# A change to a kernel

A Trainium2 kernel in raw Bass. Each change is traced through the code before it is run; then its result is given, and at the end why.

## The inputs

The reference program's inputs, by name, type and shape:

~~~text
x: float32 [16, 128, 256]
ctx_2048: float32 [16, 128, 256]
mask_BxSxS2_ff0: float32 [16, 128, 128]
g_xattn: float32 [4]
g_ffn: float32 [4]
L0_xattn_Wq: float32 [512, 256]
L0_xattn_Wk: float32 [256, 64]
L0_xattn_Wv: float32 [256, 64]
L0_xattn_Wsk: float32 [256, 64]
L0_xattn_Wsv: float32 [256, 64]
L0_xattn_Wo: float32 [256, 256]
L0_ffn_router_w: float32 [8, 256]
L0_ffn_w1: float32 [8, 256, 128]
L0_ffn_w2: float32 [8, 256, 128]
L0_ffn_w3: float32 [8, 128, 256]
L1_xattn_gamma: float32 []
L1_ffn_gate_w: float32 [8, 256]
L1_ffn_expert_w: float32 [8, 256, 256]
L1_ffn_expert_b: float32 [8, 256]
L2_xattn_wq: float32 [256, 256]
L2_xattn_bq: float32 [256]
L2_xattn_wk: float32 [256, 256]
L2_xattn_bk: float32 [256]
L2_xattn_wv: float32 [256, 256]
L2_xattn_bv: float32 [256]
L2_xattn_wo: float32 [256, 256]
L2_xattn_bo: float32 [256]
L2_ffn_factors: float32 [8, 256, 256]
L2_ffn_bias: float32 [256]
L3_ffn_w12: float32 [8, 256, 256]
L3_ffn_w3: float32 [8, 256, 128]
L3_ffn_router_w: float32 [8, 256]
L3_ffn_expert_bias: float32 [8]
L3_ffn_sw1: float32 [1024, 256]
L3_ffn_sw2: float32 [1024, 256]
L3_ffn_sw3: float32 [256, 1024]
~~~

## The kernel

This version passes the check below. Parts that the changes do not touch are left out, as marked.

~~~python
import numpy as np
from contextlib import ExitStack
import concourse.bass as bass
from concourse import mybir
F32 = mybir.dt.float32
BF16 = mybir.dt.bfloat16
F32R = mybir.dt.float32r
U32 = mybir.dt.uint32
I32 = mybir.dt.int32
ALU = mybir.AluOpType
ACT = mybir.ActivationFunctionType
AX = mybir.AxisListType
NB = 16
T = 128
C = 256
NC = C // 128
# ... lines 17 to 40 left out
    def __init__(self, sem, per, credit=0, base=0):
        self.sem, self.per, self.credit = sem, per, base + credit
        self.given = credit
    def at(self, item, k):
        return item * self.per + (k + self.credit)
def bass_program(nc, a, out, n_stages=8):
    ctx = ExitStack()
    with ctx:
# ... lines 49 to 55 left out
        def bank(n, k=1):
            return psum[:, 512 * n:512 * (n + k)]
# ... lines 58 to 66 left out
        x_done = Flag(sem("x_done"), 1)
# ... lines 68 to 93 left out
        ctxT = sb("ctxT", [128, 2, NC, T])
        q_f_at = here()
        q_f = sb("q_f", [128, 2, C])
        kv_f = sb("kv_f", [128, 2, 2, 128])
# ... lines 98 to 180 left out
        msk = q_f[:].rearrange("p s (w t) -> p s w t", w=2)
# ... lines 182 to 186 left out
        fsum = kv_f[:].rearrange("p s c k -> p (s c k)").rearrange("p (c n) -> p c n", c=NC)
# ... lines 188 to 191 left out
        def over(at, name, shape, dt=F32):
# ... lines 193 to 196 left out
        xnTh = over(q_f_at, "xnTh", [128, 2, NC, 2 * T], F32R)
# ... lines 198 to 281 left out
        xs = nc.dram_tensor("xs", (TOP_E * REGION + TOP_E * T, C), F32, kind="Internal").ap()
        ys = nc.dram_tensor("ys", (N_TILES * T, C), F32, kind="Internal").ap()
        eb_in, eb_out, eb_loaded = sem("eb_in"), sem("eb_out"), sem("eb_loaded")
        eb_split = Flag(sem("eb_split"), 5, 1)
        factors = PT[:, 2048:6144]
        fsum_ready = sem("fsum_ready")
        escr = nc.dram_tensor("escr", (3, TOP_E * C), BF16, kind="Internal").ap()
        kscr = nc.dram_tensor("kscr", (NB, 3, 128, C), BF16, kind="Internal").ap()
        qscr = nc.dram_tensor("qscr", (2, 3, 128, C), BF16, kind="Internal").ap()
        ends = {}
        w1_high, w1_low, w3_high, w3_low = sem("w1_high"), sem("w1_low"), sem("w3_high"), sem("w3_low")
        w_loaded = {k: sem(f"w_loaded{k}") for k in (1, 3, 4, 5)}
        prep_w = Flag(sem("prep_w"), 0)
        f = {}
        shared = {}
        def stage_flags(s, names, n_items=NB):
            for n, per, credit in names:
                count = NB // 2 if n[-1] in "01" else NB if (n, per, credit) in LN else n_items
                if (n, credit) not in shared:
                    shared[n, credit] = [sem(n + (f"_{credit}" if credit else "")), 0]
                entry = shared[n, credit]
                f[s, n] = Flag(entry[0], per, credit, entry[1])
                entry[1] += per * count
        given = set()
        def give(eng, keys):
            for key in keys:
                fl = f.get(key)
                if fl and fl.given and (key[1], fl.given) not in given:
                    given.add((key[1], fl.given))
                    eng.sem_inc(fl.sem, fl.given)
        LN = [("stats", 1, 0), ("mv", 1, 0), ("veps", 1, 0), ("rstd", 1, 0), ("xn", 1, 0)]
        stage_flags(0, [
            ("ctx_loaded0", 16, 0), ("ctx_loaded1", 16, 0),
            ("stats", 1, 0), ("mv", 1, 0), ("veps", 1, 0), ("rstd", 1, 0), ("xn", 1, 0), ("xnT_psum", 1, 0), ("xnT", 1, 0),
            ("qkv_psum", 1, 0), ("qkv", 2, 0), ("qparts", 4, 0), ("kparts", 4, 0), ("placed", len(VALUE_ROWS), 0),
            ("kT_psum", 1, 0), ("qT_psum", 2, 0), ("qkT", 3, 0),
            ("sq", 5, 0), ("mx", 5, 0), ("mparts", 4, 0), ("mxT_psum", 1, 0), ("mxT", 1, 0),
            ("st", 4, 0), ("p", 4, 0), ("pv", 1, 0), ("pvc", 1, 0), ("pvT", 1, 0), ("rden", 1, 0), ("on", 1, 0), ("oT_psum", 1, 0), ("oT", 1, 0), ("y", 1, 0)])
        UP_RING, DISTANCE = 4, 3
        def ff_flags(s):
            names = LN + [("xnT_psum", 1, 0), ("xnT", 1, 0), ("y", {3: 4, 5: 1, 7: 8}[s], 4 if s == 7 else 0),
                          ("acc", {3: 17, 5: 1, 7: 1}[s], {3: 8, 5: 2, 7: 2}[s])]
            if s == 5:
                names += [("bias", 4, 0)]
            else:
                names += [("lg_psum", 1, 0), ("lg", 1, 1), ("xnTh", 1, 0), ("xnTl", 1, 0)]
            if s == 3:
                names += [("route", 7, 0), ("tanh", 1, 0), ("mparts", 4, 0), ("mxT_psum", 1, 0), ("mxT", 1, 0), ("pv", 1, 0)]
            if s == 7:
                names += [(n, 8, 0) for n in ("hh", "hl", "up", "silu")] + [("h", 8, UP_RING)]
            stage_flags(s, names, NB // 2)
        STEPS_R = 13
        def per_tile(name, per=1):
            return Flag(sem(name), per)
        fr_stats, fr_mv, fr_rstd, fr_xn = per_tile("fr_stats"), per_tile("fr_mv"), per_tile("fr_rstd", 3), per_tile("fr_xn")
        fr_xT_psum, fr_xT, fr_lg_psum, fr_lg = per_tile("fr_xT_psum"), per_tile("fr_xT"), per_tile("fr_lg_psum"), per_tile("fr_lg")
        route = per_tile("fr_route", STEPS_R)
        th_ready, place_psum = per_tile("th_ready"), per_tile("place_psum")
        count_psum, table_ready, zeroed = sem("count_psum"), sem("table_ready"), sem("zeroed")
        scattered = [sem(f"scattered{k}") for k in range(4)]
        gathered = [sem(f"gathered{k}") for k in range(4)]
        combined, summed, weighed = per_tile("combined"), per_tile("summed"), per_tile("weighed", 2)
        xt_in = [sem(f"xt_in{k}") for k in range(8)]
        y_out = [sem(f"y_out{k}") for k in range(3)]
        R7 = Flag(route.sem, 18, 0, STEPS_R * (NB // 2))
        th7, place7 = Flag(th_ready.sem, 1, 0, NB // 2), Flag(place_psum.sem, 1, 0, NB // 2)
        r7_stats, r7_mv, r7_rstd, r7_xn = (Flag(fl.sem, n, 0, NB * fl.per) for fl, n in ((fr_stats, 2), (fr_mv, 2), (fr_rstd, 4), (fr_xn, 2)))
        r7_xT_psum, r7_xT, r7_lg_psum, r7_lg = (Flag(fl.sem, 1, 0, NB) for fl in (fr_xT_psum, fr_xT, fr_lg_psum, fr_lg))
        combined7, summed7 = Flag(combined.sem, 1, 0, NB), Flag(summed.sem, 1, 0, NB)
        tile_flags = ["xT_psum", "xT", "xTl", "up", "silu", "uh", "qT_psum", "hh", "hl", "pvT", "pvc"]
        stage_flags(1, [(n, 1, 0) for n in tile_flags], N_TILES)
        tile_flags7 = ["xT_psum", "xT", "qT_psum", "q_psum", "k_psum", "pvc", "pvT", "mxT_psum", "oT", "oT_psum", "on"]
        stage_flags(2, LN + [("parts", 4, 0), ("q_stored0", 16, 0), ("q_stored1", 16, 0), ("v_loaded0", 16, 0), ("v_loaded1", 16, 0), ("v", 1, 0),
                             ("sq", 4, 0), ("mx", 4, 0), ("mparts", 4, 0), ("mxT_psum", 1, 0), ("mxT", 2, 0), ("st", 4, 0), ("p", 4, 0),
                             ("pv", 1, 0), ("rden", 1, 0), ("on", 1, 0)])
        sel2_in = sem("sel2_in")
        k_in2, q_in2 = ([sem(f"{n}_in2_{u}") for u in range(3)] for n in "kq")
        ff_flags(3)
        stage_flags(4, LN + [("ctx_loaded0", 16, 0), ("ctx_loaded1", 16, 0), ("msk_loaded0", 32, 0), ("msk_loaded1", 32, 0), ("msk", 2, 0), ("quant", 6, 0), ("xT_psum", 1, 0), ("xT", 1, 0), ("q_psum", 1, 0), ("k_psum", 1, 0),
                             ("qdve", 3, 0), ("k", 2, 0), ("qT_psum", 1, 0), ("qT", 1, 0), ("sq", 1, 0), ("mx", 2, 0), ("mparts", 4, 0),
# ... lines 362 to 368 stand in the diff
            def __init__(self, st, base, names, weights, buffers):
                self.st, self.base = st, base
                (self.t_psum, self.t_high, self.t_low, self.u_psum, self.u_silu, self.u_h, self.h_psum, self.h_high, self.h_low,
                 self.d_psum, self.d_out) = (f[st, n] for n in names)
                self.wh, self.wl = weights
                self.xt, self.xTh, self.xTl, self.silt, self.ht, self.hTh, self.hTl, self.yt = buffers
            def loaded(self, j):
                return 16 * (j // 8 + 1 + (self.base and (N_TILES - j % 8 + 7) // 8))
            def stored(self, n):
                return 16 * (n + self.base * (N_TILES // 3))
        L1 = TileLoop(1, 0, tile_flags, (w1h, w1l), (xt, xTh, xTl, silt, ht, hTh1, hTl1, yt))
        L7 = TileLoop(8, 1, tile_flags7, (w7h, w7l), (xt7, xTh7, xTl7, silt7, ht7, hTh7, hTl7, yt7))
        ends[0] = (x_done.sem, NB)
        ends[1] = (L1.d_out.sem, L1.d_out.at(N_TILES, 0))
        for s in (3, 5, 7):
            fl = f[s, "acc"]
            ends[s] = (fl.sem, fl.at(NB // 2, 0))
        for n, s in enumerate((2, 4, 6)):
            ends[s] = (x_done.sem, NB * (n + 2))
        block = ctx.enter_context(nc.Block())
        def plain(eng):
            eng.sem_inc(waited, 1)
        def s0_sp_first(sp):
            for b in range(2):
                sp.dma_start(ctxT[:, b], a["ctxT"][:, b]).then_inc(f[0, f"ctx_loaded{b}"].sem, 16)
        def s0_sp(sp):
            F = lambda n: f[0, n]
            def load(b, s):
                sp.dma_start(ctxT[:, s], a["ctxT"][:, b]).then_inc(F(f"ctx_loaded{s}").sem, 16)
            def clear(q):
                if q > 0:
                    sp.wait_ge(zeroed, 16 * q)
                else:
                    sp.wait_ge(zero_ready, 2)
                if q < NB:
                    rows = xs[0:TOP_E * REGION].rearrange("(e q p) d -> q p e d", e=TOP_E, p=T)[q]
                else:
                    rows = xs[TOP_E * REGION:].rearrange("(e p) d -> p e d", p=T)
                sp.dma_start(rows, qpad[:, 0:8].rearrange("p h w -> p (h w)").unsqueeze(1).to_broadcast([T, TOP_E, C])).then_inc(zeroed, 16)
            def weights(k):
                m = 10240 // W13_PIECES
                sp.dma_start(arena[:, m * k:m * (k + 1)], a["w13"][:, m * k:m * (k + 1)]).then_inc(w_loaded[1], 16)
            for n in range(NB - 2):
                sp.wait_ge(F("qkv_psum").sem, F("qkv_psum").at(n, 1))
                load(n + 2, n % 2)
                if n >= 1:
                    clear(n - 1)
                if n % 3 == 2:
                    weights(n // 3)
            for q in range(NB - 3, NB + 1):
                clear(q)
        def front_stats(dve, t):
            sl = 2 + t % 2
            dve.wait_ge(x_done.sem, t + 1)
            if t >= 2:
                dve.wait_ge(fr_xn.sem, fr_xn.at(t - 2, 1))
            nc.vector.bn_stats(stats[:, sl], x[:, t]).then_inc(fr_stats.sem, 1)
            dve.wait_ge(fr_stats.sem, fr_stats.at(t, 1))
            nc.vector.bn_aggr(mv[:, sl], stats[:, sl]).then_inc(fr_mv.sem, 1)
        def front_rstd(pool, t):
            sl = 2 + t % 2
            P = nc.gpsimd
            pool.wait_ge(fr_mv.sem, fr_mv.at(t, 1))
            P.tensor_scalar(veps[:, sl], mv[:, sl, 1:2], EPS_LN, None, ALU.add).then_inc(fr_rstd.sem, 1)
            pool.wait_ge(fr_rstd.sem, fr_rstd.at(t, 1))
            P.tensor_tensor(rstd[:, sl], veps[:, sl], minus_half[:], ALU.pow).then_inc(fr_rstd.sem, 1)
            pool.wait_ge(fr_rstd.sem, fr_rstd.at(t, 2))
            P.tensor_scalar(nmr[:, t % 2], mv[:, sl, 0:1], rstd[:, sl], -1.0, ALU.mult, ALU.mult).then_inc(fr_rstd.sem, 1)
        def front_apply(act, t):
            sl = 2 + t % 2
            act.wait_ge(fr_rstd.sem, fr_rstd.at(t, 3))
            if t >= 4:
                act.wait_ge(scattered[t % 4], 32 * (t // 4))
            nc.scalar.activation(xn1[:, t % 4], x[:, t], ACT.Identity, scale=rstd[:, sl], bias=nmr[:, t % 2]).then_inc(fr_xn.sem, 1)
        def front_transpose(pe, t):
            pe.wait_ge(fr_xn.sem, fr_xn.at(t, 1))
            if t >= 1:
                pe.wait_ge(fr_lg.sem, fr_lg.at(t - 1, 1))
            if t >= 2:
                pe.wait_ge(route.sem, route.at(t // 2 - 1, 8))
# ... lines 449 to 679 left out
        def s0_dve(dve):
# ... lines 681 to 687 left out
            def q_view(s):
                return q_f[:, s].rearrange("p (h d) -> p h d", d=D0)
# ... lines 690 to 789 left out
        def s0_act(act):
# ... lines 791 to 800 left out
            def body(i, s, half_i):
# ... lines 802 to 838 left out
                if among(m):
                    wait("qkv_psum", m, 1)
                    A.activation(q_f[:, s], bank(0)[:, 128:384], ACT.Copy, scale=float(D0) ** -0.5).then_inc(F("qkv").sem, 1)
                    if among(b):
                        wait("placed", b, len(VALUE_ROWS))
                    A.copy(kv_f[:, s], bank(0).rearrange("p (c k) -> p c k", c=4)[:, 0:4:3, :]).then_inc(F("qkv").sem, 1)
            s0_turns(act, body)
        def s0_pe(pe):
# ... lines 847 to 859 left out
            def project(m, s, turn):
                wait(f"ctx_loaded{s}", turn, 16)
# ... lines 862 to 864 left out
                for c in range(NC):
                    t = MM(bank(0)[:, 0:384], ctxT[:, s, c], w0c[:, c], start=False, stop=(c == NC - 1), skip_group_check=True)
# ... lines 867 to 1006 left out
        def s0_pool(pool):
# ... lines 1008 to 1013 left out
            def k_split(n, s):
                kf = kv_f[:, s, :, 0:64].rearrange("p c (h d) -> p c h d", d=D0)
# ... lines 1016 to 1029 left out
            def place_values(b, s):
# ... lines 1031 to 1033 left out
                for k, (r0, c, blk, tiles) in enumerate(VALUE_ROWS):
                    if k:
                        wait("placed", b, k)
                    src = kv_f[32 * blk:32 * blk + 32, s, c, 64:128].rearrange("p (h d) -> p h d", d=D0)
# ... lines 1038 to 1157 left out
                nc.scalar.copy(xnTh[:, s], bank(0).rearrange("p (c t) -> p c t", c=NC)).then_inc(F("xnTh").sem, 1)
# ... lines 1159 to 1228 left out
            dve.wait_ge(F("xnTh").sem, F("xnTh").at(b, 1))
# ... lines 1230 to 1338 left out
            pe.wait_ge(F("xnTh").sem, F("xnTh").at(n, 1))
# ... lines 1340 to 1614 left out
        def tiles_sp(sp, L):
            def load(j):
                if j < N_TILES:
                    sl = j % 8
                    if j >= 8:
                        sp.wait_ge(L.t_psum.sem, L.t_psum.at(j - 8, 1))
                    row = sp.value_load(table[0:1, 0, j:j + 1], min_val=0, max_val=TOP_E * REGION + (TOP_E - 1) * T)
                    sp.dma_start(L.xt[:, sl], xs[bass.ds(row, T)]).then_inc(xt_in[sl], 16)
# ... lines 1623 to 1628 left out
            for j in range(6):
                load(j)
            if L.st == 1:
                sp.dma_start(wq_n, a["w4n"].rearrange("p (w o c) -> p w o c", w=2, o=2)).then_inc(w_loaded[4], 16)
            for j in range(N_TILES):
                load(j + 6)
# ... lines 1635 to 2164 left out
        def s4_sp(sp):
            F = lambda n: f[4, n]
            def load(b, s):
                sp.dma_start(ctxT[:, s], a["ctxT"][:, b]).then_inc(F(f"ctx_loaded{s}").sem, 16)
                sp.dma_start(msk[:, s, 0], a["mask"][:, b]).then_inc(F(f"msk_loaded{s}").sem, 16)
                sp.dma_start(msk[:, s, 1], a["maskT"][:, b]).then_inc(F(f"msk_loaded{s}").sem, 16)
            load(0, 0)
            load(1, 1)
            with sp.Fori(0, NB // 2 - 1) as i:
                for u in range(2):
# ... lines 2175 to 2177 left out
                    load(i * 2 + (u + 2), u)
# ... lines 2179 to 2376 left out
        def s4_pe(pe):
# ... lines 2378 to 2386 left out
            def project_values(b, s, turn):
                wait(f"ctx_loaded{s}", turn, 16)
                for c in range(2):
                    MM(bank(1)[:, C:2 * C], ctxT[:, s, c], wvT[:, c], start=(c == 0), stop=(c == 1))
            def project_keys(s):
                for g in range(2):
                    for c in range(2):
                        t = MM(bank(2)[:, 128 * g:128 * (g + 1)], wkT[:, c, g], ctxT[:, s, c], start=(c == 0), stop=(c == 1))
# ... lines 2395 to 2414 left out
                    plain(pe)
                for r in range(4):
                    wait("p", p, r // 2 + 1)
                    for g in range(4):
                        t = MM(bank(3)[32 * g:32 * (g + 1), 128 * r:128 * (r + 1)], v4[:, s, 4 * g + r], ptv[:, r, g],
                               start=(r == 0), stop=(r == 3), skip_group_check=True)
                t.then_inc(F("pv").sem, 1)
            def transpose_values(p):
                wait("pvc", p, 1)
                plain(pe)
                for r in range(4):
                    t = nc.tensor.transpose(bank(3)[:, 128 * r:128 * (r + 1)], bc_sb[:, 128 * r:128 * (r + 1)], ident[:])
                t.then_inc(F("pvT").sem, 1)
            def transpose_o(p):
                wait("oquant", p, 6)
                for c in range(2):
                    t = nc.tensor.transpose(bank(3).bitcast(BF16)[:, 512 + 128 * c:512 + 128 * (c + 1)], qo[:, 128 * c:128 * (c + 1)], identb[:])
                t.then_inc(F("oT_psum").sem, 1)
            def output(p):
                wait("oT", p, 1)
                for c in range(2):
                    t = MM(bank(3)[:, 0:C], qoT[:, c], qwT[:, 1, c], start=(c == 0), stop=(c == 1))
                t.then_inc(F("y").sem, 1)
            def first():
                transpose_x(0)
                project_values(0, 0, 0)
                project_keys(0)
                project(0)
                transpose_q(0)
            def body(pp, p, b, n, m, s, turn):
                if n is not None:
                    project_values(n, 1 - s, turn + s)
                wait("msk", b, 2)
                wait("p", b, -1)
                add_mask(s, 0, 0)
                if pp is not None:
                    transpose_o(pp)
                wait("p", b, 0)
                add_mask(s, 0, 1)
                if pp is not None:
                    output(pp)
                wait("k", b, 2)
                wait("qT", b, 1)
                for g in range(4):
                    for r in range(4):
                        t = MM(bank(4 + r)[:, 128 * g:128 * (g + 1)], qT4[32 * r:32 * r + 32, s, g], kT4[32 * r:32 * r + 32, s, g // 2], start=False, stop=True, skip_group_check=True)
                t.then_inc(F("sq").sem, 1)
                if p is not None:
                    values(p, 1 - s)
                if n is not None:
                    transpose_x(n)
                    project_keys(1 - s)
                    project(n)
                for k in range(2):
                    wait("mx", b, k + 1)
                    add_mask(s, 1, k)
                wait("mparts", b, 4)
                plain(pe)
                nc.tensor.transpose(bank(0).bitcast(BF16)[0:48, 0:128], mxp4[:].rearrange("p r h -> p (r h)"), identb[:]).then_inc(F("mxT_psum").sem, 1)
                if p is not None:
                    transpose_values(p)
                wait("mxT", b, 1)
                for r in range(4):
                    for g in range(4):
                        MM(bank(4 + r)[:, 128 * g:128 * (g + 1)], sel4[:, 4 * r + g], mxq4[:], start=False, stop=False, skip_group_check=True)
                if n is not None:
                    transpose_q(n)
                for g in range(4):
                    for r in range(4):
                        t = MM(bank(4 + r)[:, 128 * g:128 * (g + 1)], kT4[32 * r:32 * r + 32, s, g // 2], qT4[32 * r:32 * r + 32, s, g], start=False, stop=True, skip_group_check=True)
                t.then_inc(F("st").sem, 1)
            def last():
                if n_stages > 5:
                    ff_front_pe(5, pe, 0, 0)
                transpose_o(NB - 2)
                output(NB - 2)
                values(NB - 1, 1)
                transpose_values(NB - 1)
                transpose_o(NB - 1)
                output(NB - 1)
# ... lines 2495 to 2500 stand in the diff
            return f[6, RAW_SLOTS[b % 4]]
# ... lines 2502 to 2508 stand in the diff
                sp.dma_start(w7_raw[b % 4], a["w7"][:, b * W7C:(b + 1) * W7C]).then_inc(raw_in(b).sem, 16)
            for b in range(2):
                load(b)
                load_rows(b)
# ... lines 2513 to 2529 stand in the diff
            def apply(b):
                ln_apply(6, dve, b, b % 2, xn[:, b % 2, 0])
            for b in range(2):
                ln_stats(6, dve, b, None, b)
            apply(0)
            ln_stats(6, dve, 2, None, 0)
            apply(1)
            for b in range(NB):
                if b < NB - 2:
                    dve.wait_ge(F("s_psum").sem, F("s_psum").at(b, 1))
                    apply(b + 2)
                if b < NB - 3:
                    ln_stats(6, dve, b + 3, None, (b + 3) % 2)
                if n_stages > 7 and b == NB - 2:
                    pair_apply(dve, 0)
                w = slice(b * W7C, (b + 1) * W7C)
                dve.wait_ge(F("w7_high").sem, F("w7_high").at(b, 1))
                nc.vector.tensor_tensor(w7l[:, w], w7_raw[b % 4], w7h[:, w].bitcast(F32), ALU.subtract).then_inc(F("w7_low").sem, 1)
                dve.wait_ge(F("y").sem, F("y").at(b, 1))
                nc.vector.scalar_tensor_tensor(x[:, b], bank(4 + b % 2)[:, 0:C], gates[:, 3:4], x[:, b], ALU.mult, ALU.add).then_inc(x_done.sem, 1)
                if n_stages > 7 and b == NB - 3:
                    dve.wait_ge(x_done.sem, 3 * NB + 2)
                    pair_stats(dve, 0)
        def s6_act(act):
            F = lambda n: f[6, n]
            for b in range(NB):
                act.wait_ge(F("s_psum").sem, F("s_psum").at(b, 1))
                nc.scalar.activation(sgm[:, b % 2], bank(2 + b % 2).rearrange("p (n m) -> p n m", n=2), ACT.Sigmoid, scale=float(T) ** -0.5).then_inc(F("s").sem, 1)
                act.wait_ge(raw_in(b).sem, raw_in(b).at(b // 4, 16))
                nc.scalar.copy(w7h[:, b * W7C:(b + 1) * W7C], w7_raw[b % 4]).then_inc(F("w7_high").sem, 1)
        def s6_pe(pe):
            F = lambda n: f[6, n]
            MM = nc.tensor.matmul
            def scores(b):
                pe.wait_ge(F("xn").sem, F("xn").at(b, 1))
                pe.wait_ge(rows_in(b).sem, rows_in(b).at(b // 4, 16))
                for n in range(2):
                    t = MM(bank(2 + b % 2)[:, C * n:C * (n + 1)], xn[:, b % 2, 0, 128 * n:128 * (n + 1)], ctx_rows[b % 4], start=True, stop=True)
                t.then_inc(F("s_psum").sem, 1)
            scores(0)
            for b in range(NB):
                if b + 1 < NB:
# ... lines 2572 to 2582 stand in the diff
        c_in = [sem("c_in0"), sem("c_in1")]
        c_parts = Flag(sem("c_parts"), 4)
        c_out = [sem("c_out0"), sem("c_out1")]
        def ctx_split(pool, fetch):
            def one(b, u, turn):
                first = isinstance(b, int) and b < 2
                last = isinstance(b, int) and b >= NB - 2
                pool.wait_ge(c_in[u], turn * 16 + 16)
                plain(pool)
                if not first:
                    pool.wait_ge(c_out[u], turn * 16)
                split3(nc.gpsimd, pool, cnat[:, u], lambda n: cparts[:, u, n], cres[:], c_parts, b)
                pool.wait_ge(c_parts.sem, c_parts.at(b, 4))
                pool.dma_start(kscr[b].rearrange("r p n -> p r n"), cparts[:, u]).then_inc(c_out[u], 16)
                if not last:
                    fetch(b + 2, u)
            return one
        @block.sync
        def _(sp):
            sp.dma_start(x[:, 0:2], a["x"][:, 0:2]).then_inc(loaded_x[0], 16)
            for t, name in ((w0x, "w0x"), (w0c, "w0c")):
                sp.dma_start(t, a[name]).then_inc(loaded_c, 16)
            s0_sp_first(sp)
            sp.wait_ge(loaded_c, LOADS_0)
            sp.dma_start(ext0[:, 0:2400], a["ext0"].bitcast(BF16)).then_inc(loaded_s0, 16)
            sp.dma_start(w0o, a["w0o"]).then_inc(loaded_s0, 16)
            sp.dma_start(x[:, 2:NB], a["x"][:, 2:NB]).then_inc(loaded_x[1], 16)
            sp.dma_start(tri[:], a["tri"].bitcast(BF16)).then_inc(loaded_route, 16)
            for t, name in ((steer, "steer"), (wr, "wr"), (iota8, "iota8")):
                sp.dma_start(t[:], a[name]).then_inc(loaded_route, 16)
            for t, name in ((sbias, "sbias"), (bkc, "bkc"), (fb, "fb")):
                sp.dma_start(t[:], a[name]).then_inc(loaded_later, 16)
            sp.dma_start(rows4[:, 0:3], a["rows4"]).then_inc(loaded_later, 16)
            sp.dma_start(eb_n[:], a["eb"]).then_inc(eb_in, 16)
            s0_sp(sp)
            if n_stages > 1:
                tiles_sp(sp, L1)
            if n_stages > 2:
                s2_sp(sp)
                sp.dma_start(wkT, a["wkT"]).then_inc(w_loaded[3], 16)
                sp.dma_start(wvT, a["wvT"]).then_inc(w_loaded[3], 16)
                sp.dma_start(sel4, a["sel4"].bitcast(BF16)).then_inc(w_loaded[3], 16)
            if n_stages > 3:
                stage_over(sp, 3)
                sp.dma_start(factors, a["w5"]).then_inc(w_loaded[5], 16)
            if n_stages > 4:
                stage_over(sp, 4)
                s4_sp(sp)
                stage_over(sp, 5)
            if n_stages > 6:
                s6_sp(sp)
            if n_stages > 7:
                tiles_sp(sp, L7)
            done = sem("stored")
            for q in range(4):
                if n_stages == 8:
                    sp.wait_ge(f[7, "acc"].sem, f[7, "acc"].at(2 * q + 2, 0))
                    sp.wait_ge(combined7.sem, combined7.at(4 * q + 3, 1))
                else:
                    sp.wait_ge(*ends[n_stages - 1])
                sp.dma_start(out[:, 4 * q:4 * q + 4], x[:, 4 * q:4 * q + 4]).then_inc(done, 16)
            sp.wait_ge(done, 64)
        @block.scalar
        def _(act):
            for t, name in ((ident, "ident"), (gates, "gates")):
                act.dma_start(t[:], a[name]).then_inc(loaded_c, 16)
            for t, name in ((q_const, "q_const"), (k_const, "k_const"), (ohq0, "ohq0")):
                act.dma_start(t[:], a[name].bitcast(BF16)).then_inc(loaded_c, 16)
            act.dma_start(mxp0[:].rearrange("p q e r -> p (q e r)"), a["mxp0"].bitcast(BF16)).then_inc(loaded_c, 16)
            act.wait_ge(loaded_c, LOADS_0)
            A = nc.scalar
            A.activation(gates[:, 0:8], gates[:, 0:8], ACT.Tanh).then_inc(gates_ready, 1)
            for s in range(2):
                A.copy(q_parts[:, s, :, 48:64], q_const[:].rearrange("p (h r) -> p h r", h=H0))
                A.copy(k_parts[:, s, :, :, 48:64], k_const[:].rearrange("p (c h r) -> p c h r", c=2, h=HK0)).then_inc(gates_ready, 1)
            give(act, [(4, "p")])
            s0_act(act)
            for s, prog in enumerate((None, lambda: tiles_act(act, L1), lambda: s2_act(act), lambda: s3_act(act), lambda: s4_act(act),
                                      lambda: s5_act(act), lambda: s6_act(act), lambda: s7_act(act))):
                if 0 < s < n_stages:
# ... lines 2663 to 2767 left out
        def _(pe):
# ... lines 2769 to 2772 left out
            for s, prog in enumerate((None, lambda: tiles_pe(pe, L1), lambda: (s4_weights_pe(pe) if n_stages > 4 else None, s2_pe(pe)), lambda: s3_pe(pe), lambda: s4_pe(pe),
                                      lambda: s5_pe(pe), lambda: s6_pe(pe), lambda: s7_pe(pe))):
                if 0 < s < n_stages:
# ... lines 2776 to 2789 left out
                    if s == 7:
                        pe.wait_ge(f[6, "w7_low"].sem, NB)
# ... lines 2792 to 2796 left out
def layouts(inp):
# ... lines 2798 to 2806 left out
    d["ctxT"] = np.ascontiguousarray(inp["ctx_2048"].reshape(NB, T, NC, 128).transpose(3, 0, 2, 1))
# ... lines 2808 to 2896 left out
~~~

## The check

Each version is built for the chip and then run in the instruction-level simulator with its race detector on. The run must end, and the outputs must be finite and agree with the reference within bounds. A version can fail by a data race, a semaphore race, a deadlock, NaN or inf, wrong values, a read of memory that it has not written, or a refusal by the build. The simulator fills memory that was never written with NaN and refuses most reads of bytes that still belong to an earlier tile.

## Change 1, to the kernel above

~~~diff
--- before.py
+++ after.py
@@ -362,7 +362,7 @@
                              ("mxT_psum", 1, 0), ("mxT", 1, 0), ("st", 1, 0), ("p", 2, 2), ("pv", 1, 0), ("pvc", 1, 0), ("pvT", 1, 0), ("rden", 1, 0), ("on", 1, 0),
                              ("oquant", 6, 0), ("oT_psum", 1, 0), ("oT", 1, 0), ("y", 1, 0), ("fin", 2, 0)])
         ff_flags(5)
-        stage_flags(6, LN + [("w7_raw0", 16, 0), ("w7_raw1", 16, 0), ("msk_loaded0", 16, 0), ("msk_loaded1", 16, 0), ("q_stored0", 16, 0), ("q_stored1", 16, 0), ("w7_high", 1, 0), ("w7_low", 1, 0), ("ctx_loaded0", 16, 0), ("ctx_loaded1", 16, 0), ("rows_loaded0", 16, 0), ("rows_loaded1", 16, 0), ("s_psum", 1, 0), ("s", 1, 0), ("y", 1, 0)])
+        stage_flags(6, LN + [("w7_raw0", 16, 0), ("w7_raw1", 16, 0), ("msk_loaded0", 16, 0), ("msk_loaded1", 16, 0), ("q_stored0", 16, 0), ("q_stored1", 16, 0), ("w7_high", 1, 0), ("w7_low", 1, 0), ("ctx_loaded0", 16, 0), ("ctx_loaded1", 16, 0), ("v_loaded0", 16, 0), ("v_loaded1", 16, 0), ("rows_loaded0", 16, 0), ("rows_loaded1", 16, 0), ("s_psum", 1, 0), ("s", 1, 0), ("y", 1, 0)])
         ff_flags(7)
         stage_flags(8, [(n, 1, 0) for n in tile_flags7], N_TILES)
         class TileLoop:
@@ -2495,6 +2495,10 @@
             turns(pe, first, body, last)
         RAW_SLOTS = ("w7_raw0", "w7_raw1", "msk_loaded0", "msk_loaded1")
         ROW_SLOTS = ("rows_loaded0", "rows_loaded1", "q_stored0", "q_stored1")
+        COL_SLOTS = ("ctx_loaded0", "ctx_loaded1", "v_loaded0", "v_loaded1")
+        ctx_cols = [ctxT[:, 0], ctxT[:, 1]] + [q_f[:, u].rearrange("p (c t) -> p c t", c=NC) for u in range(2)]
+        def cols_in(b):
+            return f[6, COL_SLOTS[b % 4]]
         def rows_in(b):
             return f[6, ROW_SLOTS[b % 4]]
         def raw_in(b):
@@ -2502,7 +2506,7 @@
         def s6_sp(sp):
             F = lambda n: f[6, n]
             def load(b):
-                sp.dma_start(ctxT[:, b % 2], a["ctxT"][:, b]).then_inc(F(f"ctx_loaded{b % 2}").sem, 16)
+                sp.dma_start(ctx_cols[b % 4], a["ctxT"][:, b]).then_inc(cols_in(b).sem, 16)
             def load_rows(b):
                 sp.dma_start(ctx_rows[b % 4], a["ctx"][:, b]).then_inc(rows_in(b).sem, 16)
             def load_w(b):
@@ -2513,17 +2517,17 @@
                 load_w(b)
             sp.wait_ge(fsum_ready, 8)
             for b in range(2, 4):
+                load(b)
                 load_rows(b)
                 load_w(b)
             stage_over(sp, 6)
-            for b in range(NB - 2):
-                if b < NB - 4:
-                    sp.wait_ge(F("s_psum").sem, F("s_psum").at(b, 1))
-                    load_rows(b + 4)
-                    sp.wait_ge(F("w7_low").sem, F("w7_low").at(b, 1))
-                    load_w(b + 4)
+            for b in range(NB - 4):
+                sp.wait_ge(F("s_psum").sem, F("s_psum").at(b, 1))
+                load_rows(b + 4)
+                sp.wait_ge(F("w7_low").sem, F("w7_low").at(b, 1))
+                load_w(b + 4)
                 sp.wait_ge(F("y").sem, F("y").at(b, 1))
-                load(b + 2)
+                load(b + 4)
         sgm = PT[:, 5120:6144].rearrange("p (s n m) -> p s n m", s=2, n=2)
         def s6_dve(dve):
             F = lambda n: f[6, n]
@@ -2572,11 +2576,11 @@
                     scores(b + 1)
                 elif n_stages > 7:
                     pair_transpose(pe, 0)
-                pe.wait_ge(F(f"ctx_loaded{b % 2}").sem, F(f"ctx_loaded{b % 2}").at(b // 2, 16))
+                pe.wait_ge(cols_in(b).sem, cols_in(b).at(b // 4, 16))
                 pe.wait_ge(F("s").sem, F("s").at(b, 1))
                 pe.wait_ge(x_done.sem, b + (3 * NB - 1))
                 for n in range(2):
-                    t = MM(bank(4 + b % 2)[:, 0:C], ctxT[:, b % 2, n], sgm[:, b % 2, n], start=(n == 0), stop=(n == 1))
+                    t = MM(bank(4 + b % 2)[:, 0:C], ctx_cols[b % 4][:, n], sgm[:, b % 2, n], start=(n == 0), stop=(n == 1))
                 t.then_inc(F("y").sem, 1)
             if n_stages > 7:
                 pair_logits(pe, 0)
~~~

### Trace

1. The diff, hunk by hunk.
 - `stage_flags(6, ...)`: adds `v_loaded0`, `v_loaded1`, 16 per item.
 - New `COL_SLOTS`, `ctx_cols`, `cols_in`: four column slots, `ctxT[:, 0]`, `ctxT[:, 1]`, `q_f[:, 0]`, `q_f[:, 1]`.
 - `load(b)`: target `ctx_cols[b % 4]`, increment on `cols_in(b)`.
 - Preload: `load(2)` and `load(3)` added after `fsum_ready`. Main SP loop: 12 trips, `load(b + 4)` after `y` of b.
 - `s6_pe`: waits on `cols_in(b)` at `b // 4`; the matmul into bank 4 + b % 2 reads `ctx_cols[b % 4][:, n]`.

2. Semaphore counts. Names ending in 0 or 1 reserve `NB // 2` = 8 items, so 128 each. `v_loaded0` exists from stage 2, so stage 6 gets base 128. Column loads 2, 6, 10, 14 raise it to 144, 160, 176, 192. The waits `cols_in(b).at(b // 4, 16)` for turns 0 to 3 ask for the same four values. `ctx_loaded0` is used in stages 0 and 4, so its base is 256, and loads 0, 4, 8, 12 reach 272 to 320. The reservation is larger than the use, yet no printed stage after 6 takes these names. Stage 2's own increments stand in left-out lines; the reservation allots 128 to each.

3. Could two loads on one semaphore be in flight and mix their partial increments? The Trainium skill, on why a DMA adds 16, warns of exactly that. Load 4 follows `sp.wait_ge(F("y").sem, F("y").at(0, 1))`, and y(0) follows PE's wait for load 0 in full. Load 6 follows y(2), which follows load 2's 16. The last, load 15, follows y(11), behind load 11. One in flight per semaphore: closed.

4. Slot reuse inside stage 6. Load 4 writes `ctxT[:, 0]` after y(0) completed, and load 10 writes `q_f[:, 0]` after y(6). Each matmul group carries its increment on its last matmul, so the read has ended. No overwrite there.

5. Deadlock on SP? Trip 0 waits s_psum(0), w7_low(0), y(0). y(0) needs load 0, s(0), and `x_done` at least 47, the previous stage's stock. Trip 11 waits y(11), which needs load 11, issued in trip 7. Scores(12) need rows 12, issued in trip 8. PE never needs a load whose issue lies behind its own later work. The old loop's `load(b + 2)` for b = 12, 13 vanishes, and loads 14 and 15 are issued in trips 10 and 11. All 16 columns are loaded once.

6. Shapes and dtypes. `q_f` is [128, 2, 256], and `q_f[:, u]` with c = 2 gives [128, 2, 128], equal to `ctxT[:, u]`. Both come from `sb` with the default dtype. `[:, n]` gives [128, 128] stationary against `sgm[:, b % 2, n]`, 128 deep by 256. Legal in the same form as `ctxT`, with no added storage.

7. Is `q_f` free when load 2 is issued, during stage 5? `msk` is a view of `q_f`, loaded and used in stage 4. `stage_over(sp, 5)` comes after `s4_sp` and before `s6_sp`; its body is left out, but `ends[4]` is `x_done` at 64 less one stage's share, 3·16 = 48. Every batch's mask is consumed before its x_done. `ff_flags(5)` has no `xnTh`, and `fsum` is a view of `kv_f`, separate bytes. No printed stage 5 access touches `q_f`.

8. What uses `q_f` after stage 6? `xnTh = over(q_f_at, "xnTh", [128, 2, NC, 2 * T], F32R)`. It is 2·2·256·4 = 4096 bytes per partition, of which slot 0 is 2·256·4 = 2048 bytes. `q_f` is 2·256·4 = 2048 bytes from the same start. So `xnTh[:, 0]` is exactly column slots 2 and 3, and `xnTh[:, 1]` lies over `kv_f`. `ff_flags(7)` has `xnTh`, so stage 7 writes it.

9. Who writes `xnTh[:, 0]` for pair 0, and when? The line is `nc.scalar.copy(xnTh[:, s], bank(0)...)`, on ScalarE, fed by the pair's transpose. Pair 0 of stage 7 begins inside stage 6: DVE runs `pair_stats(dve, 0)` at b = 13 and `pair_apply(dve, 0)` at b = 14. PE at b = 15 runs `pair_transpose(pe, 0)` first, and only afterwards waits for column 15 and issues the matmuls that read `ctx_cols[3]` = `q_f[:, 1]`.

10. ScalarE's side: after s(15) and the `w7h` copy for b = 15, `s6_act` ends and `s7_act` follows. PE's y(15) needs s(15) and x_done 62, both available around then. The ACT copy needs the transpose, which PE issues ahead of y(15). Nothing in that chain makes the copy wait for y(15) or for load 15's bytes. The copy can write `q_f[:, 1]` while y(15) reads it, or before.

11. Can a wait at the head of stage 7 on ScalarE close this? Such a wait on `ends[6]`, x_done 64, would follow y(15) and order the copy. The ACT dispatch body after `if 0 < s < n_stages:` is left out. PE's printed case for s == 7 is `pe.wait_ge(f[6, "w7_low"].sem, NB)`. DVE issues w7_low(15) before its last x_done, so that wait would be redundant after a full stage wait. In the old code `q_f` was idle in stage 6, so no such ordering was needed for `xnTh`. No printed line supplies it.

12. Does `pair_logits(pe, 0)` help? It stands after y(15) on PE and waits for `xnTh`, thus it follows the copy. It holds nothing back on ScalarE.

13. SP's tail: `tiles_sp(sp, L7)` follows with y(11) as the last wait instead of y(13). Its loads take rows from `table`, and routing for stage 7 needs x after stage 6; the table waits are left out. This is weaker than the aliasing above.

14. Weighing: counts, slot turns and SP order close. The open access is ScalarE's write of `xnTh[:, 0]` for pair 0 against column 15 in `q_f[:, 1]`, both its PE read and its DMA write. The forecast is a data race there, with doubt only from the unseen ACT dispatch.

Verdict before the run: it fails with a data race (chance of passing: 36 in 100).

### Result

The version failed with a data race.

~~~text
RaceCondition: Single-core race (core 0)
WRITE(xnTh_51) without proper synchronization with prior op READ(q_f) which is PE instruction #7555, but this WRITE is only synchronized with PE instructions through #7554.
Prior Instruction I-20223 :  PE Matmult wait:S[x_done]>=62 out=[dt.float32@psum_set+2560:[[4096, 128], [1, 256]]] in=[dt.float32@PT_set+5632:[[6144, 128], [1, 256]], dt.float32@q_f_set+256:[[512, 128], [1, 128]]] start_tensor_calc=True stop_tensor_calc=False tile_size=(128, 128) tile_position=(0, 0) 
Current Instruction I-3286 : ACT TensorCopy out=[dt.float32r@xnTh_51_set:[[1024, 128], [1, 512]]] in=[dt.float32@psum_set:[[4096, 128], [1, 512]]]  update:S[xnTh]++1
~~~

## Trying a fix

Steps 9 and 10 found this fault. The PE read of `q_f_set+256`, with `x_done` at 62, is the first matmul of y(15), #7555; the ACT write to `xnTh_51` is ordered only through #7554. Moving `pair_transpose(pe, 0)` behind y(15) makes the transpose's increment cover both reads.

~~~diff
--- before.py
+++ after.py
@@ -2575,6 +2575,4 @@
                 if b + 1 < NB:
                     scores(b + 1)
-                elif n_stages > 7:
-                    pair_transpose(pe, 0)
                 pe.wait_ge(cols_in(b).sem, cols_in(b).at(b // 4, 16))
                 pe.wait_ge(F("s").sem, F("s").at(b, 1))
@@ -2584,4 +2582,5 @@
                 t.then_inc(F("y").sem, 1)
             if n_stages > 7:
+                pair_transpose(pe, 0)
                 pair_logits(pe, 0)
         c_in = [sem("c_in0"), sem("c_in1")]
~~~

The copy into `xnTh[:, 0]` follows the transposes, which now follow y(15), and y(15) follows load 15. y(15) needs only its column, s(15) and `x_done` 62, none of which needs the transpose, so no cycle appears. No count or byte changes. The remaining risk is a second overlap in left-out lines, such as a stage 7 buffer that the earlier end of the SP loop exposes; it looks small. Chance of passing: 86 in 100.

The patched version passed the check.

The pass confirms that the reported pair is ordered and that no other fault showed behind it; the patched version was not run on a chip. The patch cures the fault and keeps all four column slots. It gives up issuing the pair's transposes ahead of y(15), although only ScalarE's copy has to follow y(15). A wait for y(15) at the end of `s6_act` is another place. That the transposes carry the increment stands in left-out lines.

## Why change 1 failed

The rule comes from the message: a write must be synchronized with the earlier read of the same bytes. Before the change `q_f` was idle in stage 6, so PE's early transpose exposed nothing.

A chip can be harmed too: the Trainium skill's overview says that engines run in parallel and that unsynchronized access to the same memory is a real hazard. Column 15 could be overwritten before or while it is read (not run).

The trace in hindsight. Steps 8 to 10 decided it: the alias in bytes, PE's order at b = 15, and a ScalarE copy tied only to the transpose.

Step 5 is off: "`x_done` at least 47, the previous stage's stock". The stock is `ends[4]` = 16·3 = 48, one above the wait; nothing depended on it.

Step 11 left open, with the dispatch body left out, whether a full wait on ScalarE stands ahead of the pair 0 copy; the failing run settles that doubt: none does. Step 7 leaned on the unseen body of `stage_over`, and step 6 on the unseen default dtype of `sb`, which the message shows as float32. The DMA write of column 15 in step 10 is not named by the message; in the patched version it too precedes the transposes, through PE's wait on `cols_in(15)`. Step 13's weaker last wait, y(11), also stands in the patched version, which passed.

To carry over. When a change parks data in an idle buffer, list every view laid over its bytes and find the first write through each, including the next stage's work that already starts inside this one; then check that this write is ordered after the last new read or write of those bytes, and that the first new write is ordered after the last earlier use of them through any view.
